# A change to a kernel

A Trainium2 kernel in raw Bass for eight cores. Each change is traced through the code before it is run; then its result is given, and at the end why.

## The inputs

The reference program's inputs, by name, type and shape, before any split over the cores:

~~~text
x: float32 [2, 1024, 256]
cond_1024: float32 [2, 256]
L0_cond_wi: float32 [256, 256]
L0_cond_ni: float32 [256]
L0_cond_wf: float32 [256, 256]
L0_cond_nf: float32 [256]
L0_cond_wg: float32 [256, 256]
L0_cond_ng: float32 [256]
L0_cond_wo: float32 [256, 256]
L0_cond_no_: float32 [256]
L0_cond_gn: float32 [256]
L0_cond_wm1: float32 [2048, 256]
L0_cond_nm1: float32 [256]
L0_cond_wm2: float32 [256, 1024]
L0_cond_nm2: float32 [1024]
L0_cond_wa0: float32 [256, 256]
L0_cond_na0: float32 [256]
L0_cond_wa1: float32 [1792, 256]
L0_cond_na1: float32 [256]
L0_cond_wa2: float32 [256, 896]
L0_cond_na2: float32 [896]
L0_cond_wa3: float32 [1536, 256]
L0_cond_ba3: float32 [1536]
L0_cond_na3: float32 [256]
L0_cond_wr: float32 [1536]
L0_cond_wa4: float32 [1536, 1536]
L0_cond_ba4: float32 [1536]
L0_cond_na4: float32 [1536]
L1_cond_Wqkv: float32 [256, 768]
L1_cond_bqkv: float32 [768]
L1_cond_Wproj: float32 [256, 256]
L1_cond_bproj: float32 [256]
L1_cond_W1: float32 [256, 1024]
L1_cond_b1: float32 [1024]
L1_cond_W2: float32 [1024, 256]
L1_cond_b2: float32 [256]
L1_cond_Wt: float32 [256, 1536]
L1_cond_bt: float32 [1536]
L1_cond_g1: float32 [256]
L1_cond_be1: float32 [256]
L1_cond_g2: float32 [256]
L1_cond_be2: float32 [256]
L2_cond_g1: float32 [256]
L2_cond_w_ada1: float32 [512, 256]
L2_cond_b_ada1: float32 [512]
L2_cond_w_qkv: float32 [768, 256]
L2_cond_b_qkv: float32 [768]
L2_cond_w_proj: float32 [256, 256]
L2_cond_b_proj: float32 [256]
L2_cond_g2: float32 [256]
L2_cond_w_ada2: float32 [512, 256]
L2_cond_b_ada2: float32 [512]
L2_cond_w_fc1: float32 [1024, 256]
L2_cond_b_fc1: float32 [1024]
L2_cond_w_fc2: float32 [256, 1024]
L2_cond_b_fc2: float32 [256]
L3_cond_norm1_w: float32 [256]
L3_cond_film1_w: float32 [256, 512]
L3_cond_film1_b: float32 [512]
L3_cond_q_w: float32 [256, 256]
L3_cond_q_b: float32 [256]
L3_cond_k_w: float32 [256, 256]
L3_cond_k_b: float32 [256]
L3_cond_v_w: float32 [256, 256]
L3_cond_v_b: float32 [256]
L3_cond_proj_w: float32 [256, 256]
L3_cond_proj_b: float32 [256]
L3_cond_norm2_w: float32 [256]
L3_cond_film2_w: float32 [256, 512]
L3_cond_film2_b: float32 [512]
L3_cond_mlp_w1: float32 [256, 1024]
L3_cond_mlp_b1: float32 [1024]
L3_cond_mlp_w2: float32 [1024, 256]
L3_cond_mlp_b2: float32 [256]
~~~

## The kernel

This version passes the check below. Parts that the changes do not touch are left out, as marked.

~~~python
from contextlib import ExitStack
import numpy as np
import concourse.bass as bass
from concourse import mybir
F32 = mybir.dt.float32
BF16 = mybir.dt.bfloat16
ACT = mybir.ActivationFunctionType
ALU = mybir.AluOpType
AX = mybir.AxisListType
NCORES, BATCHES = 8, 2
GROUP = NCORES // BATCHES
P = 128
B, L, D = 1, 1024, 256
# ... lines 14 to 17 left out
TB = L // P
# ... lines 19 to 23 left out
H, HD = 16, 16
HG = 4
NG = B * H // HG
OUT6 = 6 * D
ADA_H = 64 * ((int(D * 4.0 * 2 / 3) + 255) // 64)
BANK = 512
MAGIC = 1.5 * 2.0 ** 23
# ... lines 31 to 36 left out
ADA_IN_OUT = {"wa0": (D, D), "wa1": (D, 2 * ADA_H), "wa2": (ADA_H, D), "wa3": (D, OUT6), "wa4": (OUT6, OUT6)}
# ... lines 38 to 42 left out
WL, WL_COLS = ranges([("qkv", KD * 3 * D), ("proj", KD * D), ("up", KD * HID), ("down", KH * D)])
# ... lines 44 to 76 left out
        self.sem, self.base = sem, 0
    def upto(self, n):
        return self.sem, self.base + n
# ... lines 80 to 90 left out
class Chain:
    def __init__(self, count):
        self.sem, self.n = count.sem, 0
    def mark(self, ins):
        ins.then_inc(self.sem, 1)
        self.n += 1
    def settle(self, eng):
        eng.wait_ge(self.sem, self.n)
    def link(self, eng, ins):
        self.mark(ins)
        self.settle(eng)
# ... lines 102 to 131 left out
def condition(nc, m, S, io):
# ... lines 133 to 165 left out
    above, below = spare[0], spare[1]
# ... lines 167 to 182 left out
    def steps(tag, *names):
# ... lines 184 to 198 left out
    INS = {"wa0": row_a, "wa1": row_b, "wa2": row_a, "wa3": row_b}
    OUTS = {"wa0": row_b, "wa1": row_a, "wa2": row_b, "wa3": row_a}
# ... lines 201 to 208 left out
    with nc.Block() as block:
# ... lines 210 to 249 left out
        def _(pool):
# ... lines 251 to 258 left out
            def root(tag):
                begin(pool, tag, "rstd")
                pool.tensor_tensor(st[0:B, 2:3], st[0:B, 1:2], m.neghalf[0:B, 0:1], ALU.pow).then_inc(row_step.sem, 1)
# ... lines 262 to 264 left out
            pool.tensor_tensor(cst[:, 10:11], cst[:, 9:10], m.neghalf[:, 0:1], ALU.pow).then_inc(row_step.sem, 1)
# ... lines 266 to 271 left out
        def _(act):
# ... lines 273 to 292 left out
            def squares(tag):
                k, src, tmp = ADA_IN_OUT[tag][0], INS[tag], OUTS[tag]
                begin(act, tag, "squares")
                nc.scalar.activation(tmp[0:B, 0:k], src[0:B, 0:k], ACT.Square, accum_out=st[0:B, 0:1]).then_inc(row_step.sem, 1)
            def ints(tag):
                k = ADA_IN_OUT[tag][0]
                begin(act, tag, "ints")
                nc.scalar.activation(xT_u[:, 0:k // P, :], m.ps[:, TURN:TURN + k // P * B].rearrange("p (k b) -> p k b", b=B),
                                     ACT.Copy, bias=-MAGIC).then_inc(row_step.sem, 1)
# ... lines 302 to 328 left out
            nc.scalar.activation(m.cond_ints, m.ps[:, C_TURN:C_TURN + KD], ACT.Copy, bias=-MAGIC).then_inc(cols_ready.sem, 1)
# ... lines 330 to 425 left out
        def _(dve):
# ... lines 427 to 503 left out
            def params_out():
                begin(dve, "wa4", "out")
                dve.wait_ge(*shift_ready.upto(1))
                src = halves(m.ps[:, 0:OUT6])
# ... lines 508 to 593 left out
    S.close(rows_in=16, w_absum=len(W0_GATES), w_sums_mm=1, w_shifted=len(W0_GATES))
class RestWeights:
# ... lines 596 to 622 left out
        ch, mean = self.m.dve_chain, self.m.wmean
# ... lines 624 to 636 left out
    def shift_near(self, act):
        act.wait_ge(*self.scales.upto(1))
        for name, part, of in self.NEAR:
            i, w = W0_REST.index(name), self.raw(name)[:, self.piece(name, part, of)]
            self.nc.scalar.activation(w, w, ACT.Copy, scale=self.scale[:, i:i + 1], bias=MAGIC).then_inc(self.shifted.sem, 1)
# ... lines 642 to 656 left out
        S.close(w_absum=len(self.parts), w_sums_mm=1, w_scales=1, w_shifted=len(self.NEAR), w_shifted_far=len(self.FAR))
class LaterParams:
# ... lines 659 to 701 left out
        ch = self.m.dve_chain
# ... lines 703 to 706 left out
    def scaling(self, pool):
        pool.wait_ge(*self.scales.upto(1))
        for i in range(2):
            w = self.ada(i)[0]
            pool.tensor_tensor(w, w, self.small[:, 4 + i:5 + i].to_broadcast([P, w.shape[1]]), ALU.mult).then_inc(self.scaled.sem, 1)
# ... lines 712 to 746 left out
    def read_row(self, act, j, bank):
# ... lines 748 to 750 left out
        for h, (to, plus) in enumerate(self.targets(j)):
            ins = self.nc.scalar.activation(to, self.m.ps[0:B, bank + h * D:bank + (h + 1) * D], ACT.Copy, scale=scale, bias=plus)
        ins.then_inc(self.read.sem, 1)
# ... lines 754 to 759 left out
        mark, link = self.m.pool_chain.mark, lambda ins: self.m.pool_chain.link(pool, ins)
# ... lines 761 to 781 left out
        S.close(params_out=16)
# ... lines 783 to 806 left out
def hgrn_gates(nc, m, S, g, io):
# ... lines 808 to 814 left out
    am, rec, cq = a.f32(2, 3, CT), a.f32(2, 3, CT), a.f32(2, 3, CT)
# ... lines 816 to 818 left out
    ch = m.dve_chain
    BESIDE = 2
    REST_SUMS = 5 * BANK
    FILLS = [("rows", n) for n in range(6)] + [("row", j) for j in range(BESIDE)]
# ... lines 823 to 826 left out
    def wait_free(eng, x):
        n = slot_of[x] - 2
        if n >= 0:
            what, j = FILLS[n]
            eng.wait_ge(*{"rows": ints_ready, "row": later.read}[what].upto(j + 1))
# ... lines 832 to 835 left out
    with nc.Block() as block:
# ... lines 837 to 905 left out
        def _(pool):
# ... lines 907 to 913 left out
            for c in range(CH):
# ... lines 915 to 917 left out
                pool.tensor_tensor(rstd[:, p, :], ve[:, p, :], m.neghalf[:, 0:CT], ALU.pow).then_inc(rstd_ready.sem, 1)
# ... lines 919 to 923 left out
        def _(pe):
            def turn(c):
# ... lines 926 to 998 left out
    S.close(var_ready=CH, rstd_ready=CH, quant_ready=3 * CH, turned=6 * CH, ints_ready=6 * CH, gates_mm=T,
            gates_read=3 * T, film_ready=CH, weighted=CH + 1)
    rest.close(S)
    return later
def hgrn_scan(nc, m, S, g, later):
    chan_mm, chan_ready, scanned, back_mm, normed, var_ready, rstd_ready = S(
# ... lines 1005 to 1017 left out
    am, rec, cq, dq = a.f32(2, CT), a.f32(2, CT), a.f32(2, CT), a.f32(2, CT)
    squares = a.bf16(CT, D)
    ch = m.dve_chain
# ... lines 1021 to 1023 left out
    gn, no = m.srow[:, 3 * D:4 * D], m.srow[:, 4 * D:5 * D]
    with nc.Block() as block:
# ... lines 1026 to 1029 left out
        def _(dve):
# ... lines 1031 to 1042 left out
            for c in range(CH):
# ... lines 1044 to 1064 left out
                last.then_inc(normed.sem, 1)
                dve.wait_ge(*normed.upto(c + 1))
# ... lines 1067 to 1099 left out
        def _(pool):
# ... lines 1101 to 1104 left out
            for c in range(CH):
                p = c % 2
                for i in range(2):
                    pool.wait_ge(*var_ready.upto(2 * c + i + 1))
                    pool.tensor_tensor(rstd[:, p, :], ve[:, p, :], m.neghalf[:, 0:CT], ALU.pow).then_inc(rstd_ready.sem, 1)
# ... lines 1110 to 1114 left out
        def _(pe):
# ... lines 1116 to 1125 left out
            def to_tokens(c):
                pe.wait_ge(*scanned.upto(KD * (c + 1)))
                if c:
                    pe.wait_ge(*normed.upto(c))
# ... lines 1130 to 1145 left out
        def _(act):
            load_table(nc, m, act, ACT.Copy)
            def channels(c):
                if c >= 2:
                    act.wait_ge(*scanned.upto(KD * (c - 1)))
                for k in range(KD):
                    for j, dst in enumerate((fT, iT)):
                        act.wait_ge(*chan_mm.upto(4 * c + 2 * k + j + 1))
                        nc.scalar.activation(dst[:, c % 2, k, :], m.ps[:, j * BANK:(j + 1) * BANK],
                                             ACT.Copy).then_inc(chan_ready.sem, 1)
# ... lines 1156 to 1164 left out
    S.close(chan_mm=4 * CH, chan_ready=4 * CH, scanned=KD * CH, back_mm=CH, normed=CH, var_ready=2 * CH,
            rstd_ready=2 * CH, quant_ready=CH, turned=2 * CH, ints_ready=2 * CH, out_mm=T, out_ready=T - CT, added=CH - 1)
    later.close(S)
def turn_chunk(nc, m, pe, src, c, rows_there, turned, read, tiles=CT):
# ... lines 1169 to 1173 left out
        bank = (6 + k) * BANK
# ... lines 1175 to 1194 left out
def rows_read(nc, m, act, att, c, out_mm, out_ready, added, dq=None):
    if c >= 2:
        act.wait_ge(*added.upto(c - 1))
    for t in range(CT):
# ... lines 1199 to 1201 left out
        nc.scalar.activation(att[:, c % 2, t, :], m.ps[:, at:at + D], ACT.Copy, scale=scale).then_inc(out_ready.sem, 1)
# ... lines 1203 to 1219 left out
def residual(pool, m, att, out_ready, added, c, gate):
# ... lines 1221 to 1223 left out
    for t in range(CT):
        ins = pool.tensor_tensor(att[:, p, t, :], att[:, p, t, :], m.param(c * CT // TB, gate), ALU.mult)
        m.pool_chain.mark(ins)
    m.pool_chain.settle(pool)
    for t in range(CT):
        ins = pool.tensor_tensor(x[:, t, :], x[:, t, :], att[:, p, t, :], ALU.add)
        if t < CT - 1:
            m.pool_chain.mark(ins)
    ins.then_inc(added.sem, 1)
# ... lines 1233 to 1236 left out
def ternary_mlp(nc, m, S, io, layer):
# ... lines 1238 to 1265 left out
    am, rec, cq = a.f32(2, CT), a.f32(2, CT), a.f32(2, CT)
    hss, hve, hrstd = a.f32(HIDDEN, 1), a.f32(HIDDEN, 1), a.f32(HIDDEN, 1)
    ham, hrec, hcq, hdq = a.f32(2, 1), a.f32(2, 1), a.f32(2, 1), a.f32(SCALES, 1)
    ch = m.dve_chain
# ... lines 1270 to 1291 left out
    with nc.Block() as block:
# ... lines 1293 to 1431 left out
        def _(pool):
            link = lambda ins: m.pool_chain.link(pool, ins)
            def rows_rstd(c):
                pool.wait_ge(*var_ready.upto(c))
                pool.tensor_tensor(rstd[:, c % 2, :], ve[:, c % 2, :], m.neghalf[:, 0:CT], ALU.pow).then_inc(rstd_ready.sem, 1)
            def norm_rows(c):
# ... lines 1438 to 1446 left out
                pool.tensor_tensor(rstd2[:, p, :], ss[:, p, :], m.neghalf[:, 0:CT], ALU.pow).then_inc(rstd2_ready.sem, 1)
# ... lines 1448 to 1451 left out
            def shift_rows(c):
                rows = u[:, c % 2, :, :]
                pool.wait_ge(*film_ready.upto(c))
                pool.tensor_tensor(rows, rows, over_tiles(m.param(c * CT // TB, shift_row)), ALU.add).then_inc(weighted.sem, 1)
# ... lines 1456 to 1474 left out
            for i in range(T + LAG + 3):
                if gated and i < T:
# ... lines 1477 to 1485 left out
                    pool.tensor_tensor(hrstd[:, s, :], hve[:, s, :], m.neghalf[:, 0:1], ALU.pow).then_inc(hid_rstd.sem, 1)
# ... lines 1487 to 1551 left out
        def _(act):
            load_table(nc, m, act, ACT.Copy)
            def read_bank(dst, n, done, upto):
                act.wait_ge(*done.upto(upto))
                bank = (4 + n % 2) * BANK
                nc.scalar.activation(dst, m.ps[:, bank:bank + BANK], ACT.Copy, bias=-MAGIC).then_inc(ints_ready.sem, 1)
# ... lines 1558 to 1596 left out
            def read_out(i):
# ... lines 1598 to 1601 left out
                nc.scalar.activation(att[:, i % 4, :], m.ps[:, at:at + D], ACT.Copy, scale=hdq[:, i % SCALES, :]).then_inc(out_ready.sem, 1)
# ... lines 1603 to 1606 left out
            def high_weights():
                act.wait_ge(*raw_in.upto(16))
                nc.scalar.activation(qkv_high, qkv_raw, ACT.Copy).then_inc(w_high.sem, 1)
# ... lines 1610 to 1636 left out
    S.close(w_high=1, next_in_qkv=16, hid_scale=T, film_ready=CH - 1, row_ss=CT * n_norm, weighted=CH - 1, rstd2_ready=n_norm, var_ready=CH - 1, rstd_ready=CH - 1, quant_ready=CH - 1, turned=2 * CH,
            ints_ready=2 * CH + 2 * T, up_mm=n_up * T,
            gate_ready=T, hid_ready=T if gated else 0, hid_var=T if gated else 0, hid_rstd=T if gated else 0,
            hid_normed=T if gated else 0, hid_quant=T, hid_turned=2 * T, out_mm=T, out_ready=T, added=pool_rows, pre_ready=0 if gated else T,
            biased=0 if gated else CH)
# ... lines 1642 to 1648 left out
    S.close(stored=16)
def dense_rows(nc, m, dve, ch, c, p, hf, bn, mv, ve, rstd, var_ready, rstd_there, eps, scale, shift, centred, x=None):
# ... lines 1651 to 1654 left out
    mark, settle, link = ch.mark, lambda: ch.settle(dve), lambda i: ch.link(dve, i)
# ... lines 1656 to 1686 left out
def row_roots(pool, m, c, ve, rstd, var_there, rstd_ready, n=CT):
    pool.wait_ge(*var_there)
    pool.tensor_tensor(rstd[:, c % 2, 0:n], ve[:, c % 2, 0:n], m.neghalf[:, 0:n], ALU.pow).then_inc(rstd_ready.sem, 1)
class FirstRows:
# ... lines 1691 to 1695 left out
        self.ve, self.rstd, self.am, self.rec, self.cq, self.ss, self.rstd2 = (a.f32(1, CT) for _ in range(7))
# ... lines 1697 to 1701 left out
        self.layer, self.centred, self.quantized = layer, layer < 2, layer == 2
# ... lines 1703 to 1726 left out
    def quantize(self, nc, m, dve):
        if self.quantized:
            ch = m.dve_chain
            link = lambda i: ch.link(dve, i)
            rows, am, rec, cq = self.rows[:, 0], self.am[:, 0, :], self.rec[:, 0, :], self.cq[:, 0, :]
# ... lines 1732 to 1740 left out
    def weight(self, pool, m, weight):
# ... lines 1742 to 1745 left out
        pool.tensor_tensor(self.rstd2[:, 0, :], self.ss[:, 0, :], m.neghalf[:, 0:CT], ALU.pow).then_inc(self.rstd2_ready.sem, 1)
# ... lines 1747 to 1751 left out
    def quantize_weighted(self, nc, m, dve):
        ch = m.dve_chain
        link = lambda i: ch.link(dve, i)
        am, rec, cq, rstd2 = self.am[:, 0, :], self.rec[:, 0, :], self.cq[:, 0, :], self.rstd2[:, 0, :]
        dve.wait_ge(*self.weighted_ready.upto(1))
        link(nc.vector.tensor_reduce(am, self.weighted, AX.X, ALU.max, apply_absolute_value=True))
# ... lines 1758 to 1780 left out
def high_part(nc, m, act, high, c, k, turned, high_ready, n=CW):
    act.wait_ge(*turned.upto(2 * c + k + 1))
    nc.scalar.activation(high[:, c % 2, k, 0:n], m.ps[:, (6 + k) * BANK:(6 + k) * BANK + n], ACT.Copy).then_inc(high_ready.sem, 1)
# ... lines 1784 to 1793 left out
def later_weights(pool, m, layer):
    raw = raw_weights(m)
    for name in LATER:
        at, n = WL[name]
        src, high, low = raw[:, at:at + n], m.w[:, at:at + n], m.w[:, WL_COLS + at:WL_COLS + at + n]
        if layer == 2:
            m.pool_chain.link(pool, pool.tensor_scalar(src, src, 1.0, -1.0, ALU.min, ALU.max))
            ins = pool.tensor_scalar(high, src, MAGIC, MAGIC, ALU.add, ALU.subtract)
        else:
            ins = pool.tensor_tensor(low, src, high, ALU.subtract)
        m.pool_chain.link(pool, ins)
def attention_rows(nc, m, S, io, layer):
# ... lines 1806 to 1823 left out
    am, rec, cq = a.f32(2, CT), a.f32(2, CT), a.f32(2, CT)
# ... lines 1825 to 1827 left out
    ch = m.dve_chain
# ... lines 1829 to 1835 left out
    with nc.Block() as block:
        @block.sync
        def _(sp):
# ... lines 1839 to 1841 left out
            def write_pair(c, pair):
                for half, (src, done) in enumerate(zip(halves, (qk_high, qk_low))):
                    sp.wait_ge(*done.upto(4 * c + 2 * (pair + 1)))
                    sp.dma_start(io["qk"][half, pair::2, :, c * CW:(c + 1) * CW].rearrange("b p n -> p b n"),
                                 src[:, c, pair::2, :]).then_inc(qk_out[pair].sem, 16)
# ... lines 1847 to 1849 left out
            sp.wait_ge(*stacks.preset.upto(2))
# ... lines 1851 to 1857 left out
        def _(dve):
# ... lines 1859 to 1894 left out
            def qk_outputs(c):
                for n, i in enumerate(QK_ORDER):
# ... lines 1897 to 1899 left out
                    src = m.ps[:, i * BANK:(i + 1) * BANK] if dense else qf[:, i, :]
                    nc.vector.scalar_tensor_tensor(q_low[c][i], src, qk_bias[i], q_high[c][i], ALU.add,
                                                   ALU.subtract).then_inc(qk_low.sem, 1)
            def v_outputs(c):
# ... lines 1904 to 1906 left out
                for t in range(CT):
                    dve.wait_ge(*v_mm.upto(2 * c + t // 2 + 1))
                    psv = m.ps[:, 4 * BANK + t * D:4 * BANK + (t + 1) * D]
                    if dense:
                        ins = nc.vector.tensor_tensor(m.v[:, c * CT + t, :], psv, vb, ALU.add)
                    else:
                        ins = nc.vector.scalar_tensor_tensor(m.v[:, c * CT + t, :], psv, dq[:, p, t:t + 1], vb, ALU.mult, ALU.add)
                    ins.then_inc(v_ready.sem, 1)
# ... lines 1915 to 1936 left out
        def _(act):
# ... lines 1938 to 1949 left out
            def scale_rows(c):
# ... lines 1951 to 1953 left out
                nc.scalar.activation(dq_row[:, c % 2, :], m.ps[:, 6 * BANK:7 * BANK], ACT.Copy).then_inc(dq_ready.sem, 1)
# ... lines 1955 to 1959 left out
            for c in range(CH):
                p = c % 2
                for n, i in enumerate(QK_ORDER):
                    if dense:
                        act.wait_ge(*qk_mm.upto(4 * c + n + 1))
                        src = m.ps[:, i * BANK:(i + 1) * BANK]
                    else:
                        act.wait_ge(*scaled.upto(4 * c + n + 1))
                        src = qf[:, i, :]
                    nc.scalar.activation(q_high[c][i], src, ACT.Identity, bias=qk_bias[i]).then_inc(qk_high.sem, 1)
# ... lines 1970 to 1974 left out
        def _(pe):
            def turn(c):
# ... lines 1977 to 1984 left out
                for t in range(CT):
                    mm = nc.tensor.matmul(m.ps[:, 6 * BANK + t * P:6 * BANK + (t + 1) * P], dq[:, c % 2, t:t + 1].to_broadcast([P, P]),
                                          m.ident[:, :], start=True, stop=True)
                mm.then_inc(dq_mm.sem, 1)
            def qk_products(c):
                p = c % 2
                pe.wait_ge(*(low_ready if dense else high_ready).upto(2 * (c + 1)))
                for n, i in enumerate(QK_ORDER):
# ... lines 1993 to 2000 left out
                    if n == (1 if dense else 3) and c + 1 < CH:
                        turn(c + 1)
# ... lines 2003 to 2016 left out
            turn(0)
# ... lines 2018 to 2025 left out
    S.close(var_ready=CH - 1, rstd_ready=CH - 1, film_ready=CH - 1, turned=2 * CH, high_ready=2 * CH, low_ready=2 * CH if dense else 0, qk_mm=4 * CH,
            qk_high=4 * CH, qk_low=4 * CH, v_mm=2 * CH, v_ready=T, dq_mm=0 if dense else CH, dq_ready=0 if dense else CH,
            scaled=0 if dense else 4 * CH, qk_out0=32 * CH, qk_out1=32 * CH, cols_in=16 if layer == 1 else 0,
            rows_in=ROW_LOADS, film_in=16 * B)
SHIFT = 3 * HD
# ... lines 2031 to 2033 left out
AHEAD = TB // CT * (B - 1)
SLOTS = 3
HALF = L // 2
NH = 2 * NG
TQ = HALF // P
UNITS = HG * TQ * 2
STEP_UNITS = UNITS // TB
STEP_ORDER = (("keys", 0), "tile", ("keys", 1), ("values", 0), "tile", "tile", ("values", 1), "tile")
OUT_STEP = 2
FIRST_UNITS = HG * TQ
FIRST_PAIRS = FIRST_UNITS // 2
# ... lines 2045 to 2048 left out
FIRST_FILLS = ("pair",) * 2 + ("unit",) + ("unit", "unit", "pair") * (FIRST_PAIRS - 2) + ("unit",) * 3
def place(h):
    i = h // 2
    return i // (H // HG), i % (H // HG), h % 2
class Stacks:
    def __init__(self, m, S, io):
        a = Arena(m.arena)
        a.at = 2 * T * D
        self.q, self.k = a.bf16(STACKS, HG // 2, L), a.bf16(STACKS, HG // 2, L)
        self.key_words = m.arena[:, 2 * T * D + STACK_WORDS // 2:2 * T * D + STACK_WORDS]
        self.arrived = S(*(f"stack_in{i}" for i in range(STACKS)))
        self.preset, self.first_in = S("preset", "first_in")
        self.io = io
    def load(self, sp, i):
        b, hg, _ = place(2 * i)
        cols = slice(b * L, (b + 1) * L)
        self._queries(sp, i % STACKS, hg, slice(0, L), cols, self.arrived[i % STACKS])
        self._keys(sp, i % STACKS, hg, slice(0, L), cols, self.arrived[i % STACKS])
    def load_first_keys(self, sp, c):
        cols = slice(c * HALF, (c + 1) * HALF)
        self._keys(sp, 0, place(0)[1], cols, cols, self.first_in)
    def load_first_queries(self, sp, c):
        cols = slice(c * HALF, (c + 1) * HALF)
        self._queries(sp, 0, place(0)[1], cols, cols, self.arrived[0] if c else self.first_in)
    def _rows(self, half, blk, hg, odd, cols):
        rows = self.io["qk"][half, blk + hg // 2, 64 * (hg % 2):64 * (hg % 2) + 64, cols]
        return rows.rearrange("(j two p) n -> two p j n", two=2, p=HD)[odd]
    def _queries(self, sp, s, hg, to, cols, arrived):
        for odd in range(2):
            for r, half in enumerate((0, 0, 1)):
                at = HALF_ROWS * odd + r * HD
                sp.dma_start(self.q[at:at + HD, s, :, to], self._rows(half, 0, hg, odd, cols)).then_inc(arrived.sem, 16)
    def _keys(self, sp, s, hg, to, cols, arrived):
        for odd in range(2):
            for r, half in enumerate((0, 1, 0)):
                at = HALF_ROWS * odd + r * HD
                sp.dma_start(self.k[at:at + HD, s, :, to], self._rows(half, 2, hg, odd, cols)).then_inc(arrived.sem, 16)
    def clear(self, pool):
        for odd in range(2):
            pool.memset(self.key_words[HALF_ROWS * odd + 32:HALF_ROWS * (odd + 1), :], TWO_ONES).then_inc(self.preset.sem, 1)
def attention(nc, m, S, io, layer):
    s_mm, maxed, neg_ready, max_turned, max_read = S("s_mm", "maxed", "neg_ready", "max_turned", "max_read")
    row_in = S(*(f"row_in{i}" for i in range(2)))
    st_mm, exped, pv_mm, ot_ready, o_turned, normed, v_copied, ones_set = S(
# ... lines 2093 to 2099 stand in the diff
    stack_in, q_st, k_st = stacks.arrived, stacks.q, stacks.k
    a = Arena(m.arena)
    v = a.f32(T, D)
    o_rows = a.f32(T, D)
    a.at += STACK_WORDS
    v_st = a.f32(2, TB, HG, 32)
    prob = a.f32(SLOTS, HG, HALF)
    o_t = a.f32(2, HALF)
    maxes, neg = a.f32(2, UNITS // 2, 2), a.f32(2, UNITS // 2)
    max_t, first_max_t = a.bf16(2, P), a.bf16(HALF)
# ... lines 2110 to 2115 stand in the diff
    ch = m.dve_chain
    steps = NH * TB
    units = FIRST_UNITS + (NH - 1) * UNITS
    def first_col(pair, odd):
        return (2 * (pair // TQ) + odd) * TQ + pair % TQ
    def unit_at(u):
        if u < FIRST_UNITS:
            return 0, first_col(*divmod(u, 2)), 1
        h, n = divmod(u - FIRST_UNITS, UNITS)
        two, half, odd = n // 4, n // 2 % 2, n % 2
        return h + 1, (2 * (two // TQ) + odd) * TQ + two % TQ, half
    def last_of(h):
        return FIRST_UNITS + h * UNITS
    fills = {step: [] for step in range(-1, steps)}
    done, last_turn = 0, steps
    for step in fills:
        upto = min(FIRST_UNITS + STEP_UNITS * (step + 1) + AHEAD_UNITS, units)
        if step == last_turn:
            fills[step].append(("turn", NH - 1))
        for u in range(done, upto):
            fills[step].append(("unit", u))
            h, n = divmod(u - FIRST_UNITS, UNITS)
            if u >= FIRST_UNITS and n + 1 == (TURN_BEHIND if h else 2):
                fills[step].append(("turn", h))
# ... lines 2140 to 2142 left out
        if step % TB == OUT_STEP and step > TB:
            fills[step].append(("out", step // TB - 1))
# ... lines 2145 to 2148 left out
    ring = [x for step in range(-1, steps) for x in fills_of(step)] + [("out", NH - 1)]
    slot_of = {x: n for n, x in enumerate(ring)}
    def rows_of(h):
        return 16 * (HG * (h // 2) + 2 if h % 2 == 0 else HG * (h // 2 + 1))
# ... lines 2153 to 2158 left out
    def ring_bank(x):
        return RING[slot_of[x] % len(RING)] * BANK
    def first_shifts(eng, odd):
        eng.dma_start(q_st[shift_row(odd), 0, :, 0:HALF], first_max_t[odd:HG:2, :]).then_inc(row_in[0].sem, 16)
    with nc.Block() as block:
        @block.sync
        def _(sp):
            def load_maxima(h):
                s, q = h // 2 % STACKS, h % 2
                sp.wait_ge(*max_read.upto(h + 1))
                if h == 0:
                    first_shifts(sp, 0)
                for j in range(HG if h else 0):
                    sp.dma_start(q_st[shift_row(j), s, j // 2, q * HALF:(q + 1) * HALF],
                                 max_t[j * TQ:(j + 1) * TQ, q, :]).then_inc(row_in[q].sem, 16)
            stacks.load_first_queries(sp, 1)
            stacks.load(sp, 1)
            for h in range(NH):
                load_maxima(h)
                i = h // 2 + 2
                if h % 2 == 0 and i < NG:
                    if h == 0:
                        sp.wait_ge(*qk_out1.upto(0))
                    if i >= STACKS:
                        sp.wait_ge(*st_mm.upto(4 * TB * (i - STACKS + 1)))
                    stacks.load(sp, i)
        @block.gpsimd
        def _(pool):
            pool.wait_ge(*negated.upto(1))
            pool.memset(v_st, 0.0).then_inc(ones_set.sem, 1)
# ... lines 2189 to 2198 stand in the diff
                b, hg, _ = place(2 * i)
                if i >= 2:
                    pool.wait_ge(*pv_mm.upto(2 * TB * (i - 1)))
                for t in range(TB):
                    ins = pool.tensor_copy(v_st[:, i % 2, t, :, 0:HD],
                                           v[:, b * TB + t, hg * HG * HD:(hg + 1) * HG * HD].rearrange("p (j d) -> p j d", j=HG))
# ... lines 2205 to 2217 stand in the diff
                if x[0] == "turn":
                    pe.wait_ge(*neg_ready.upto(x[1] + 1))
                    if x[1] == 0:
                        for t in range(TQ):
                            mm = nc.tensor.transpose(m.ps[0:HG, bank + t * P:bank + (t + 1) * P], neg[:, 0, t::TQ], m.ident[:, :])
                        mm.then_inc(max_turned.sem, 1)
                        return
                    nc.tensor.transpose(m.ps[0:HG * TQ, bank:bank + P], neg[:, x[1] % 2, :], m.ident[:, :]).then_inc(max_turned.sem, 1)
                    return
                h, col, half = unit_at(x[1])
                i = h // 2
# ... lines 2229 to 2233 left out
            def row_scores(h, col, half, bank):
                s, j, q = h // 2 % STACKS, col // TQ, TQ * (h % 2) + col % TQ
# ... lines 2236 to 2238 left out
            def spread(pair):
                if pair >= 2:
                    pe.wait_ge(*pair_read.upto(pair - 1))
                for n in range(2):
                    if n and pair == 0:
                        pe.wait_ge(*negated.upto(1))
                    for odd in range(2):
                        bank, col = (2 + 2 * (pair % 2) + odd) * BANK, first_col(pair, odd)
                        j, t = divmod(col, TQ)
# ... lines 2248 to 2252 left out
            def key_scores(step, r):
                h, t = step // TB, step % TB
# ... lines 2255 to 2257 left out
                if step:
                    pe.wait_ge(*exped.upto(2 * (step - 1) + r + 1))
# ... lines 2260 to 2265 left out
            def values(step, r):
                h, t = step // TB, step % TB
                if r == 0:
                    if t == 0:
                        if h % 2 == 0:
                            pe.wait_ge(*v_copied.upto(h // 2 + 1))
                        if h:
                            pe.wait_ge(*ot_ready.upto(h))
                    pe.wait_ge(*exped.upto(2 * step + 2))
                cols = slice(r * HALF // 2, (r + 1) * HALF // 2)
                for j in range(HG):
                    mm = nc.tensor.matmul(m.ps[32 * j:32 * j + 32, PV_BANK + cols.start:PV_BANK + cols.stop], v_st[:, h // 2 % 2, t, j, :],
                                          prob[:, step % SLOTS, j, cols], start=(t == 0 and r == 0), stop=(t == TB - 1 and r == 1))
                if r:
                    mm.then_inc(pv_mm.sem, 1)
            def turn_outputs(h, bank):
                pe.wait_ge(*ot_ready.upto(h + 1))
                for t in range(TQ):
                    at = bank + t * P
                    mm = nc.tensor.transpose(m.ps[:, at:at + P], o_t[:, h % 2, t * P:(t + 1) * P], m.ident[:, :])
                mm.then_inc(o_turned.sem, 1)
# ... lines 2287 to 2292 left out
                    for odd in range(2):
                        warm_half(odd, (2 + odd) * BANK, n)
            keep_warm(nc, m, PV_BANK // BANK, WARM_FIRST[layer])
            pe.wait_ge(*stacks.first_in.upto(16 * 3 * LOADS // 2))
            tiles, pair = list(early), 0
            for what in FIRST_FILLS:
                if what == "pair":
                    spread(pair)
                    pair += 1
                else:
                    x = tiles.pop(0)
# ... lines 2304 to 2310 stand in the diff
                    warm_halves(*(HALF,) * WARM_TURN)
                fill(x)
                warm_halves(HALF, HALF // 2)
            pe.wait_ge(*pair_read.upto(FIRST_PAIRS))
            for step in range(steps):
                tiles = fills_of(step)
                for what in STEP_ORDER:
                    if what == "tile":
                        if tiles:
                            fill(tiles.pop(0))
                    elif what[0] == "keys":
                        key_scores(step, what[1])
                    elif step:
                        values(step - 1, what[1])
# ... lines 2325 to 2329 left out
            for r in range(2):
                values(steps - 1, r)
            keep_warm(nc, m, 2, WARM_END)
            fill(("out", NH - 1))
        @block.vector
        def _(dve):
            def tile_max(x):
                if x[0] != "unit":
# ... lines 2338 to 2340 left out
                bank = ring_bank(x)
                dve.wait_ge(*s_mm.upto(u + 1))
                if h == 0:
                    dve.wait_ge(*pair_read.upto(u // 2 + 1))
                    more = above[:, u // 2, u % 2, :]
                    nc.vector.tensor_tensor_reduce(more, m.ps[:, bank:bank + BANK], more, 1.0, LOWEST, ALU.add, ALU.max,
                                                   accum_out=maxes[:, 0, col, 0:1]).then_inc(maxed.sem, 1)
                    return
                nc.vector.tensor_reduce(maxes[:, h % 2, col, half:half + 1], m.ps[:, bank:bank + BANK], AX.X, ALU.max).then_inc(maxed.sem, 1)
                if u == units - 1:
                    negate(h)
                elif h >= 2 and u == last_of(h - 1):
                    negate(h - 1)
            def negate(h):
                dve.wait_ge(*maxed.upto(last_of(h)))
                if h >= 2:
                    dve.wait_ge(*max_turned.upto(h - 1))
                nc.vector.tensor_reduce(neg[:, h % 2, :], maxes[:, h % 2, :, :] if h else maxes[:, 0, :, 0:1], AX.X, ALU.max, negate=True).then_inc(neg_ready.sem, 1)
            def normalize(h):
                b, hg, q = place(h)
                dve.wait_ge(*o_turned.upto(h + 1))
                bank = ring_bank(("out", h))
                src = m.ps[:, bank:bank + BANK].rearrange("p (t j d) -> p t j d", t=TQ, j=HG)
# ... lines 2364 to 2371 stand in the diff
            for n, x in enumerate(early):
                if n == FIRST_UNITS:
# ... lines 2374 to 2388 stand in the diff
            def exps(step):
                for r in range(2):
                    act.wait_ge(*st_mm.upto(2 * step + r + 1))
                    if step >= SLOTS and r == 0:
                        act.wait_ge(*pv_mm.upto(step - SLOTS + 1))
                    nc.scalar.activation(prob[:, step % SLOTS, 2 * r:2 * r + 2, :].rearrange("p j n -> p (j n)"),
                                         m.ps[:, (2 + 2 * r) * BANK:(4 + 2 * r) * BANK], ACT.Exp, scale=scale).then_inc(exped.sem, 1)
            def read_outputs(h):
                act.wait_ge(*pv_mm.upto(TB * (h + 1)))
                if h >= 2:
                    act.wait_ge(*o_turned.upto(h - 1))
                nc.scalar.activation(o_t[:, h % 2, :], m.ps[:, PV_BANK:PV_BANK + HALF], ACT.Copy).then_inc(ot_ready.sem, 1)
            def read_maxima(h):
                act.wait_ge(*max_turned.upto(h + 1))
                if h >= 2:
                    act.wait_ge(*row_in[h % 2].upto(rows_of(h - 2)))
                bank = ring_bank(("turn", h))
                if h == 0:
                    nc.scalar.activation(first_max_t[0:HG, :], m.ps[0:HG, bank:bank + HALF], ACT.Copy).then_inc(max_read.sem, 1)
                    act.wait_ge(*max_read.upto(1))
# ... lines 2409 to 2414 stand in the diff
                nc.scalar.activation(m.w[:, at:at + n], raw_weights(m)[:, at:at + n], ACT.Copy).then_inc(w_high.sem, 1)
            load_table(nc, m, act, ACT.Exp)
            for pair in range(FIRST_PAIRS):
                act.wait_ge(*pair_mm.upto(pair + 1))
                bank = (2 + 2 * (pair % 2)) * BANK
                nc.scalar.activation(above[:, pair, :, :].rearrange("p j n -> p (j n)"), m.ps[:, bank:bank + L], ACT.Relu).then_inc(pair_read.sem, 1)
            act.wait_ge(*qk_out1.upto(0))
            for x in early:
                if x[0] == "turn":
                    read_maxima(x[1])
            for step in range(steps):
                exps(step)
# ... lines 2427 to 2432 stand in the diff
                    high_piece(step - TB)
# ... lines 2434 to 2440 stand in the diff
def quantize_outputs(nc, m, dve, c):
    mark, link = m.dve_chain.mark, lambda i: m.dve_chain.link(dve, i)
    o, u = m.o[:, c * CT:(c + 1) * CT, :], m.v[:, c * CT:(c + 1) * CT, :]
    am, scale, dq = (m.out_scales[:, i, c, :] for i in range(3))
    link(nc.vector.tensor_reduce(am, o, AX.X, ALU.max, apply_absolute_value=True))
    mark(nc.vector.tensor_scalar(dq, am, 1e-5, m.wmean[:, 1:2], ALU.max, ALU.mult))
    link(nc.vector.tensor_scalar(am, am, 1e-5, 1.0 / 127, ALU.max, ALU.mult))
    link(nc.vector.reciprocal(scale, am))
    for t in range(CT):
        last = nc.vector.tensor_scalar(u[:, t, :], o[:, t, :], scale[:, t:t + 1], MAGIC, ALU.mult, ALU.add)
        if t < CT - 1:
            mark(last)
    return last
def projection(nc, m, S, layer):
# ... lines 2455 to 2462 left out
    ch = m.dve_chain
# ... lines 2464 to 2466 left out
    with nc.Block() as block:
        @block.vector
        def _(dve):
            def rows(c):
# ... lines 2471 to 2476 left out
                if c >= AHEAD:
                    quantize_outputs(nc, m, dve, c).then_inc(quant_ready.sem, 1)
# ... lines 2479 to 2509 left out
        def _(pool):
            following.root(m, pool)
            for n in range(CT // 2, T // 2):
                tiles = slice(2 * n, 2 * n + 2)
                pool.wait_ge(*scaled_out.upto(n + 1 if dense else n - CT // 2 + 1))
                m.pool_chain.mark(pool.tensor_tensor(m.X[:, tiles, :], m.X[:, tiles, :], product[:, tiles, :], ALU.add))
        @block.scalar
        def _(act):
            load_table(nc, m, act, ACT.Copy)
# ... lines 2519 to 2526 left out
            for t in range(0 if dense else CT, 0 if dense else T):
                act.wait_ge(*out_mm.upto(t // 2 * 2 + 2))
                at = out_bank(t // CT, t % CT)
                done = nc.scalar.activation(product[:, t, :], m.ps[:, at:at + D], ACT.Copy,
# ... lines 2531 to 2534 left out
        def _(pe):
            def turn(c):
# ... lines 2537 to 2545 left out
                else:
                    turn_chunk(nc, m, pe, m.v[:, c * CT:(c + 1) * CT, :], c, quant_ready.upto(c - AHEAD + 1) if c >= AHEAD else None, turned, high_ready)
# ... lines 2548 to 2565 left out
    S.close(turned=2 * CH, high_ready=2 * CH, low_ready=2 * CH if dense else 0, quant_ready=0 if dense else CH - AHEAD, out_mm=T, scaled_out=(T if dense else T - CT) // 2)
def dense_mlp(nc, m, S, io, layer):
# ... lines 2568 to 2577 left out
    ch = m.dve_chain
# ... lines 2579 to 2598 left out
    with nc.Block() as block:
# ... lines 2600 to 2670 left out
        def _(pool):
# ... lines 2672 to 2679 left out
            for c in range(CH + 1):
                if 1 <= c < CH:
                    row_roots(pool, m, c, ve, rstd, var_ready.upto(c), rstd_ready)
                if c:
# ... lines 2684 to 2686 left out
                    pool.tensor_tensor(x, x, over_tiles(bias((c - 1) * CT // TB)), ALU.add).then_inc(biased.sem, 1)
# ... lines 2688 to 2694 left out
        def _(pe):
            def turn(c):
# ... lines 2697 to 2729 left out
        def _(act):
# ... lines 2731 to 2751 left out
            def weight_scaling(which):
                act.wait_ge(*w_scales.upto(1))
                for i in which:
                    nc.scalar.activation(raw_parts[i], raw_parts[i], ACT.Copy, scale=wscale[:, i:i + 1]).then_inc(w_scaled.sem, 1)
# ... lines 2756 to 2765 left out
    S.close(var_ready=CH - 1, rstd_ready=CH - 1, film_ready=CH - 1, turned=2 * CH, high_ready=2 * CH, low_ready=2 * CH, up_mm=KH * CH,
            gelu_ready=KH * CH, hid_high=KH * CH, hid_low=KH * CH, out_mm=T, out_ready=T - CT, gated=CT, biased=CH)
    if prepares:
        S.close(w_absum=n_w, w_sums_mm=1, w_scales=1, w_shifted=n_w, **{f"next_in_{n}": 16 for n in WL})
def wide_rows(nc, m, S, io):
# ... lines 2771 to 2786 left out
    ch = m.dve_chain
# ... lines 2788 to 2804 left out
    with nc.Block() as block:
# ... lines 2806 to 2809 left out
        def _(dve):
            def take_own():
                for r in range(GROUP):
                    x, flag = m.X[:, r * OT:(r + 1) * OT, :], m.own_flags[:, r:r + 1]
                    if r == 0:
                        ins = nc.vector.tensor_scalar(m.own, x, flag, None, ALU.mult)
                    else:
                        ins = nc.vector.scalar_tensor_tensor(m.own, x, flag, m.own, ALU.mult, ALU.add)
# ... lines 2818 to 2831 left out
            def qk_lows(c):
                for k in range(KD):
                    dve.wait_ge(*qk_high.upto(KD * c + k + 1))
                    src, bias, halves = qk_part(c, k)
                    nc.vector.scalar_tensor_tensor(halves[1], src, bias, halves[0], ALU.add, ALU.subtract).then_inc(qk_low.sem, 1)
# ... lines 2837 to 2873 left out
        def _(act):
            load_table(nc, m, act, ACT.Copy)
            def weight_high(name):
                act.wait_ge(*raw_in[name].upto(16))
                nc.scalar.activation(part(name), raw_part(name), ACT.Copy).then_inc(w_high.sem, 1)
# ... lines 2879 to 2883 left out
            def qk_highs(c):
                for k in range(KD):
                    act.wait_ge(*qk_mm.upto(KD * c + k + 1))
                    src, bias, halves = qk_part(c, k)
                    nc.scalar.activation(halves[0], src, ACT.Identity, bias=bias).then_inc(qk_high.sem, 1)
# ... lines 2889 to 2896 left out
        def _(pe):
            def turn(c):
# ... lines 2899 to 2930 left out
    S.close(var_ready=CH, rstd_ready=CH, film_ready=CH, turned=KD * n, high_ready=KD * n, low_ready=KD * n, qk_mm=KD * n,
            qk_high=KD * n, qk_low=KD * n, v_mm=2 * CH, v_ready=CT // 2 * CH, v_halved=CH - 1, rows_in=ROW_LOADS, film_in=16 * B, w_high=len(LATER),
            **{f"next_in_{n}": 16 for n in LATER})
def wide_attention(nc, m, S, layer):
    scores_mm, neg_ready, exped, p_turned, p_high, p_low, pv_mm, normed = S(
# ... lines 2936 to 2943 left out
    neg, total, rec = a.f32(2, 1), a.f32(4, 1), a.f32(2, 1)
    assert a.at <= RAW_AT
    scale = D ** -0.5
    ch = m.dve_chain
    PAIRS = ((0, 0), (0, 1), (1, 0))
    with nc.Block() as block:
# ... lines 2950 to 2958 left out
        def _(pe):
            def scores(g):
                if g >= 2:
                    pe.wait_ge(*exped.upto(g - 1))
# ... lines 2963 to 2968 left out
            def turn(g):
                pe.wait_ge(*exped.upto(g + 1))
# ... lines 2971 to 2976 left out
            def values(g):
# ... lines 2978 to 2980 left out
                if g >= 2:
                    pe.wait_ge(*normed.upto(g - 1))
                at = (6 + g % 2) * BANK
                pairs = [((high, low)[i][:, g % 2, t, :], m.v_halves[l][:, t, :]) for t in range(TB) for i, l in PAIRS]
                split_products(nc, m.ps[:, at:at + D], pairs).then_inc(pv_mm.sem, 1)
# ... lines 2986 to 2995 left out
        def _(dve):
            def row_max(g):
                dve.wait_ge(*scores_mm.upto(g + 1))
                if g >= 2:
                    dve.wait_ge(*exped.upto(g - 1))
# ... lines 3001 to 3007 left out
            def normalize(g):
                ch.link(dve, nc.vector.reciprocal(rec[:, g % 2, :], total[:, g % 4, :]))
                dve.wait_ge(*pv_mm.upto(g + 1))
                at = (6 + g % 2) * BANK
                nc.vector.tensor_scalar(m.o[:, g, :], m.ps[:, at:at + D], rec[:, g % 2, :], None, ALU.mult).then_inc(normed.sem, 1)
# ... lines 3013 to 3021 left out
        def _(act):
            load_table(nc, m, act, ACT.Exp)
            def exp(g):
# ... lines 3025 to 3027 left out
                if g >= 4:
                    act.wait_ge(*normed.upto(g - 3))
                nc.scalar.activation(prob[:, g % 2, :], m.ps[:, 2 * (g % 2) * BANK:2 * (g % 2 + 1) * BANK], ACT.Exp, scale=scale,
                                     bias=neg[:, g % 2, :], accum_out=total[:, g % 4, :]).then_inc(exped.sem, 1)
            def high_of(g):
                act.wait_ge(*p_turned.upto(g + 1))
                if g >= 2:
                    act.wait_ge(*pv_mm.upto(g - 1))
                nc.scalar.activation(high[:, g % 2, :, :].rearrange("p t n -> p (t n)"), m.ps[:, 4 * BANK:6 * BANK],
                                     ACT.Copy).then_inc(p_high.sem, 1)
# ... lines 3038 to 3042 left out
    S.close(scores_mm=OT, neg_ready=OT, exped=OT, p_turned=OT, p_high=OT, p_low=OT, pv_mm=OT, normed=OT, v_halved=2)
# ... lines 3044 to 3050 left out
    ch = m.dve_chain
# ... lines 3052 to 3080 left out
    S.close(turned=KD, high_ready=KD, low_ready=KD, out_mm=1)
# ... lines 3082 to 3089 left out
    ch = m.dve_chain
# ... lines 3091 to 3100 left out
        bank = j % UP_BANKS * BANK
# ... lines 3102 to 3157 left out
    S.close(turned=KD, high_ready=KD, low_ready=KD, up_mm=KH, gelu_ready=KH, hid_high=KH, hid_low=KH, out_mm=OT, biased=1)
# ... lines 3159 to 3186 left out
        m.ps = ctx.enter_context(nc.psum_tensor("ps", [P, 8 * BANK], F32))
        m.param = lambda b, i: m.prow[:, (b * PMAX + i) * D:(b * PMAX + i + 1) * D]
        S = Counts(nc, ctx)
        m.dve_chain, m.act_chain, m.pool_chain, m.pe_chain = (Chain(c) for c in S("dve_chain", "act_chain", "pool_chain", "pe_chain"))
# ... lines 3191 to 3262 left out
~~~

## The check

Each version is built for the chip and then run in the instruction-level simulator with its race detector on. The run must end, and the outputs must be finite and agree with the reference within bounds. A version can fail by a data race, a semaphore race, a deadlock, NaN or inf, wrong values, a read of memory that it has not written, or a refusal by the build. The simulator fills memory that was never written with NaN and refuses most reads of bytes that still belong to an earlier tile.

## Change 1, to the kernel above

~~~diff
--- before.py
+++ after.py
@@ -2093,7 +2093,7 @@
         "st_mm", "exped", "pv_mm", "ot_ready", "o_turned", "normed", "v_copied", "ones_set")
     w_high, = S("w_high")
     pair_mm, pair_read, qk_out1 = S("pair_mm", "pair_read", "qk_out1")
-    negated, = S("negated")
+    negated, out_copied = S("negated", "out_copied")
     high_pieces = [(name, WL[name][0] + at, BANK) for name in LATER for at in range(0, WL[name][1], BANK)] if layer == 1 else []
     later_in = dict(zip(LATER, S(*(f"next_in_{n}" for n in LATER))))
     stacks = Stacks(m, S, io)
@@ -2110,6 +2110,8 @@
     rec = a.f32(2, TQ, HG)
     above = a.f32(FIRST_PAIRS, 2, HALF)
     minus_k = a.bf16(HG // 2, HALF)
+    def turned_copy(h):
+        return above[:, h % 2, 0, :]
     assert a.at <= RAW_AT + WL["proj"][0]
     m.o = o_rows
     scale = HD ** -0.5
@@ -2189,10 +2191,24 @@
             pool.wait_ge(*ones_set.upto(1))
             pool.memset(v_st[:, :, :, :, HD:HD + 1], 1.0).then_inc(ones_set.sem, 1)
             pool.wait_ge(*ones_set.upto(2))
+            def normalize(h):
+                b, hg, q = place(h)
+                pool.wait_ge(*out_copied.upto(h + 1))
+                src = turned_copy(h).rearrange("p (t j d) -> p t j d", t=TQ, j=HG)
+                tile = b * TB + q * TQ
+                for t in range(TQ):
+                    dst = o_rows[:, tile + t, hg * HG * HD:(hg + 1) * HG * HD].rearrange("p (j d) -> p j d", j=HG)
+                    ins = pool.tensor_tensor(dst, src[:, t, :, 0:HD], src[:, t, :, HD:HD + 1].to_broadcast([P, HG, HD]), ALU.divide)
+                    if t < TQ - 1:
+                        m.pool_chain.mark(ins)
+                ins.then_inc(normed.sem, 1)
             for i in range(NG):
                 if i == 2:
                     add_output_bias(pool, m, layer)
+                    normalize(0)
                 if i == 3:
+                    normalize(1)
+                    normalize(2)
                     if layer == 1:
                         pool.wait_ge(*w_high.upto(len(high_pieces)))
                     later_weights(pool, m, layer)
@@ -2205,13 +2221,15 @@
                     if t < TB - 1:
                         m.pool_chain.mark(ins)
                 ins.then_inc(v_copied.sem, 1)
+            for h in range(NG - 1, NH - 1):
+                normalize(h)
         @block.tensor
         def _(pe):
             def fill(x):
                 n, bank = slot_of[x], ring_bank(x)
                 if n >= len(RING):
                     what, j = ring[n - len(RING)]
-                    pe.wait_ge(*{"unit": maxed, "turn": max_read, "out": normed}[what].upto(j + 1))
+                    pe.wait_ge(*{"unit": maxed, "turn": max_read, "out": out_copied}[what].upto(j + 1))
                 if x[0] == "out":
                     turn_outputs(x[1], bank)
                     return
@@ -2304,7 +2322,7 @@
                     fill(x)
                     if pair == FIRST_PAIRS:
                         warm_halves(HALF, HALF // 2)
-                    elif x[1] % 2 == 0:
+                    else:
                         warm_half(0, PV_BANK, HALF)
             for x in tiles:
                 if x[0] == "turn":
@@ -2364,8 +2382,7 @@
                 ch.link(dve, nc.vector.reciprocal(rec[:, q, :, :], src[:, :, :, HD]))
                 tile = b * TB + q * TQ
                 dst = o_rows[:, tile:tile + TQ, hg * HG * HD:(hg + 1) * HG * HD].rearrange("p t (j d) -> p t j d", j=HG)
-                nc.vector.tensor_tensor(dst, src[:, :, :, 0:HD], rec[:, q, :, :].unsqueeze(3).to_broadcast([P, TQ, HG, HD]),
-                                        ALU.mult).then_inc(normed.sem, 1)
+                ch.mark(nc.vector.tensor_tensor(dst, src[:, :, :, 0:HD], rec[:, q, :, :].unsqueeze(3).to_broadcast([P, TQ, HG, HD]), ALU.mult))
             dve.wait_ge(*stacks.first_in.upto(16 * 3 * LOADS // 2))
             whole = HALF_ROWS + SHIFT
             nc.vector.tensor_scalar(minus_k[0:whole, :, :], k_st[0:whole, 0, :, HALF:L], -1.0, None, ALU.mult).then_inc(negated.sem, 1)
@@ -2374,15 +2391,8 @@
                     negate(0)
                 tile_max(x)
             for step in range(steps):
-                if step % TB == OUT_STEP + 1 and step > TB:
-                    normalize(step // TB - 1)
                 for x in fills_of(step):
                     tile_max(x)
-                if AHEAD and layer == 2 and step == steps - TB + OUT_STEP + 2:
-                    dve.wait_ge(*normed.upto(NH // B))
-                    dve.wait_ge(*v_copied.upto(NG // B))
-                    for c in range(AHEAD):
-                        ch.mark(quantize_outputs(nc, m, dve, c))
             normalize(NH - 1)
         @block.scalar
         def _(act):
@@ -2409,6 +2419,14 @@
                     first_shifts(act, 1)
                     return
                 nc.scalar.activation(max_t[0:HG * TQ, h % 2, :], m.ps[0:HG * TQ, bank:bank + P], ACT.Copy).then_inc(max_read.sem, 1)
+            def copy_outputs(h):
+                act.wait_ge(*o_turned.upto(h + 1))
+                if h == 0:
+                    act.wait_ge(*maxed.upto(FIRST_UNITS))
+                if h >= 2:
+                    act.wait_ge(*normed.upto(h - 1))
+                bank = ring_bank(("out", h))
+                nc.scalar.activation(turned_copy(h), m.ps[:, bank:bank + BANK], ACT.Copy).then_inc(out_copied.sem, 1)
             def high_piece(i):
                 name, at, n = high_pieces[i]
                 act.wait_ge(*later_in[name].upto(16))
@@ -2427,6 +2445,8 @@
                 for x in fills_of(step):
                     if x[0] == "turn":
                         read_maxima(x[1])
+                    elif x[0] == "out":
+                        copy_outputs(x[1])
                 if step % TB == 0 and step:
                     read_outputs(step // TB - 1)
                 if 0 <= step - TB < len(high_pieces):
@@ -2434,7 +2454,7 @@
             read_outputs(NH - 1)
     loads = [len([i for i in range(NG) if i % STACKS == s]) for s in range(STACKS)]
     S.close(s_mm=units, maxed=units, pair_mm=FIRST_PAIRS, pair_read=FIRST_PAIRS, negated=1, neg_ready=NH, max_turned=NH, max_read=NH, st_mm=2 * steps,
-            exped=2 * steps, pv_mm=steps, ot_ready=NH, o_turned=NH, normed=NH, v_copied=NG, preset=2, ones_set=2,
+            exped=2 * steps, pv_mm=steps, ot_ready=NH, o_turned=NH, normed=NH - 1, out_copied=NH - 1, v_copied=NG, preset=2, ones_set=2,
             row_in0=rows_of(NH - 2), row_in1=rows_of(NH - 1), w_high=len(high_pieces),
             **{f"next_in_{n}": 16 for n in LATER if layer == 1},
             first_in=16 * 3 * LOADS // 2, **{f"stack_in{s}": loaded(s, n) for s, n in enumerate(loads)})
~~~

### Trace

1. The hunks, in order.
- H1: new semaphore `out_copied` beside `negated`.
- H2: `turned_copy(h)` names `above[:, h % 2, 0, :]`; no new space.
- H3: Pool gains `normalize(h)`: reads `turned_copy`, writes `o_rows`, increments `pool_chain` and `normed`; called at `i == 2` (h=0) and `i == 3` (h=1, 2).
- H4: Pool calls `normalize` for h=3..6 after its loop; the PE's ring wait for "out" changes from `normed` to `out_copied`.
- H5: `elif x[1] % 2 == 0` becomes `else`, so more warm matmuls into `PV_BANK`.
- H6: DVE's `normalize` marks `dve_chain` instead of `normed`.
- H7: DVE loses its per-step `normalize` and the AHEAD quantisation; only `normalize(NH - 1)` stays.
- H8, H9: ACT gains `copy_outputs(h)`, called for "out" entries.
- H10: `normed=NH - 1, out_copied=NH - 1` in `S.close`.

2. Constants. B=1, L=1024, P=128 give TB=8; NG=4, NH=8, HALF=512, TQ=4, FIRST_UNITS=16, FIRST_PAIRS=8, steps=64. `AHEAD = TB // CT * (B - 1)` is 0.

3. Does H7 drop work that layer 2 needs? The removed block begins `if AHEAD and layer == 2`, and AHEAD is 0, so it never ran. `projection` quantises for `c >= AHEAD`, meaning every c. The waits removed with it, on `normed` and `v_copied`, never ran either.

4. Counts. "out" entries are added for `step % TB == OUT_STEP and step > TB`: steps 10, 18, 26, 34, 42, 50, 58, giving h=0..6. The ring adds ("out", 7), which the PE fills at the end and which is in no step's fills. ACT therefore copies 7 times and `out_copied` reaches 7. Pool normalises 0; 1, 2; then `range(3, 7)`: seven increments of `normed`. Both agree with the close. h=7 is left to DVE, which waits `o_turned.upto(8)`; nothing printed waits for an eighth `normed`. `place(7)` is hg=3, q=1: tiles 4..7, columns 192..255, disjoint from h=6 (tiles 0..3).

5. Is `above` free when ACT overwrites it? Its first users are ACT's Relu and DVE's `tensor_tensor_reduce`, which reads and writes `more` and increments `maxed`. `copy_outputs(0)` runs `act.wait_ge(*maxed.upto(FIRST_UNITS))`. `unit_at` gives head 0 exactly for u<16, and DVE takes units in order, so all sixteen uses are finished. `copy_outputs(1)` writes `above[:, 1, 0, :]` with no such wait of its own, but ACT passed the wait at step 10, ahead of step 18. The tile's tail may lie over raw qkv words, as the assert allows up to `WL["proj"][0]`. The printed SP block issues only stack and maxima loads, and `later_weights` and `high_piece` use LATER names. LATER's definition is left out, though the assert's bound fits its starting at proj.

6. Reuse of the two copies. h=2 rewrites slot 0 and waits `normed.upto(1)`, normalize(0); h=3 waits 2; h=6 waits 5, normalize(4). The slot is always the one h-2 read. Only the fourth divide of each normalize increments `normed`; are the first three finished too? The Trainium skill states that a Q7 core starts instruction N+1 only after its own share of N, and that an instruction completes when all eight cores are done. The fourth's completion therefore covers the others. Their outputs are disjoint tiles and each reads only `src`, so there is no dependency between Pool cores among the four.

7. Who wrote what Pool reads? `turn_outputs` transposes four 128×128 blocks, filling the bank's 512 columns; ACT copies all of them, then increments `out_copied`, on which Pool waits for h+1. The view `(t j d)` is 4·4·32; divides read d=0..15 and d=16. Column 16 comes from `v_st[..., HD:HD + 1]` set to 1.0, so it is a sum of exponentials, positive in ordinary data. The rest of `v_st` is memset to 0. No unwritten byte is met.

8. Legality. Pool has no PSUM access by the Trainium skill; both operands are in `above` and the output is in `o_rows`, all SBUF f32. The broadcast is [P, 4, 1] to [P, 4, 16]. `ALU.divide` in a Pool `tensor_tensor` is new among the printed lines, which show `pow`, `mult`, `add` and `subtract` there; the Trainium skill does not say whether Pool takes divide. ACT reading a PSUM bank as f32 is ordinary.

9. Ring bank. PE refills an "out" bank after `out_copied.upto(j + 1)`, the completion of ACT's only read. DVE no longer reads those banks for h<7. No bank is shared between engines without order.

10. Can ACT and PE block each other? At step 10 ACT runs `exps(10)`, then the copy. The PE issues keys 0, one tile, keys 1, and so on. A tile before keys 1 would block only if it needed an "out" from the same step, and it is the first tile, so any such "out" is from an earlier step. ACT finished step 9's work without needing keys of step 10. `turn_outputs(0)` needs `ot_ready` 1, from `read_outputs(0)` at ACT step 8, which needs `pv_mm` 8, issued in PE step 8. ACT handles turns and outs in `fills_of` order, the PE's order.

11. Pool against ACT and PE. i=0 and i=1 do not wait on `pv_mm`. At i=2 normalize(0) needs step 10, then `pv_mm` 16, PE step 16. `copy_outputs(2)` at step 26 needs `normed` 1: free. At i=3 normalize(1) and (2) need the copies at steps 18 and 26; the second needs only `normed` 1. `copy_outputs(3)` at step 34 needs `normed` 2 and `copy_outputs(4)` at step 42 needs 3, both before `later_weights`. `copy_outputs(5)` at step 50 needs normalize(3), behind `w_high`, `later_weights` and `pv_mm` 32. `w_high` comes from ACT's pieces at steps from 8 on. PE already needs `v_copied` 4 for h=6, step 48, behind the same `w_high` wait, so the pieces end earlier. `v_copied` 3 is needed at step 32, after i=2. No cycle closes.

12. H5. FIRST_FILLS has units 0..12 before `pair` reaches 8, then three with `warm_halves`. Even units 0 and 12 already warmed, so the new matmuls at odd units lie inside the same window. They write `PV_BANK`, which ACT reads only after `values` restarts it with `start=(t == 0 and r == 0)`. The body of `warm_half` is left out; its arguments are unchanged.

13. Semaphore order. `normed` is incremented only by Pool in this block, `out_copied` only by ACT, and the `pool_chain` marks are counted in `n`, so a later `settle` waits for them. The number of semaphores in use cannot be formed here; one more is small.

14. Weighing. No fault follows from the printed lines. The riskiest new access is ACT's overwrite of `above`, closed by `maxed.upto(FIRST_UNITS)` for the first copy and `normed.upto(h - 1)` afterwards. What remains is the build accepting divide on Pool and the extra semaphore. The forecast is a pass.

Verdict before the run: it passes the check (chance of passing: 82 in 100).

### Result

The version was refused by the build.

~~~text
AssertionError: tensor_tensor on nc.gpsimd: divide with in0 dt.float32, in1 dt.float32 and out dt.float32 has no Pool-engine datapath: with a floating-point out the Pool engine runs only pow, or add, subtract and mult on floating-point inputs (neuron-cc: NCC_IBIR766 "the Pool engine only supports pow/add/subtract/mult for float TensorTensor", or NCC_IXCG966 / NCC_IXCG083 when in0 is a 32- or 64-bit integer); use nc.vector.tensor_tensor
  line 3217, in <lambda>: lambda: attention(nc, m, S, io, 1),
  line 2187, in attention: @block.gpsimd
  line 2208, in _: normalize(0)
  line 2201, in normalize: ins = pool.tensor_tensor(dst, src[:, t, :, 0:HD], src[:, t, :, HD:HD + 1].to_broadcast([P, HG, HD]), ALU.divide)
~~~

## Trying a fix

The build refuses `ALU.divide` in the Pool `tensor_tensor`: with float32 inputs and output, Pool runs only pow, add, subtract and mult. The change brought the line in with Pool's `normalize(h)`. The message comes from its first call, `normalize(0)`, at line 2208; line 2201 is the divide. Step 8 named this risk and left it open. The repair must keep the work on Pool and form the quotient from allowed operations. `m.neghalf` supplies the exponent -0.5, so a pow and a square turn each of the 16 sums in column `HD` of the copy into its reciprocal, and four multiplies follow. Both new results need a `link` before their reader. They stay in the copy, which ACT rewrites only after `normed`. No other printed Pool instruction divides.

~~~diff
--- before.py
+++ after.py
@@ -2196,8 +2196,11 @@
                 pool.wait_ge(*out_copied.upto(h + 1))
                 src = turned_copy(h).rearrange("p (t j d) -> p t j d", t=TQ, j=HG)
+                sums = turned_copy(h).rearrange("p (n d) -> p n d", n=TQ * HG)[:, :, HD]
+                m.pool_chain.link(pool, pool.tensor_tensor(sums, sums, m.neghalf[:, 0:1].to_broadcast([P, TQ * HG]), ALU.pow))
+                m.pool_chain.link(pool, pool.tensor_tensor(sums, sums, sums, ALU.mult))
                 tile = b * TB + q * TQ
                 for t in range(TQ):
                     dst = o_rows[:, tile + t, hg * HG * HD:(hg + 1) * HG * HD].rearrange("p (j d) -> p j d", j=HG)
-                    ins = pool.tensor_tensor(dst, src[:, t, :, 0:HD], src[:, t, :, HD:HD + 1].to_broadcast([P, HG, HD]), ALU.divide)
+                    ins = pool.tensor_tensor(dst, src[:, t, :, 0:HD], src[:, t, :, HD:HD + 1].to_broadcast([P, HG, HD]), ALU.mult)
                     if t < TQ - 1:
                         m.pool_chain.mark(ins)
~~~

Only pow and mult remain in Pool's `normalize`, both already used there on float32. The sums are positive, and pow followed by a square adds only a few roundings. The two links wait on Pool's own chain, so they close no cycle; the counts of `normed` and `out_copied` stay 7, and no space is added. What can still fail is something the refusal hid: a race on `above`, the extra semaphore or a left-out line. A pass is likelier than not. Chance of passing: 77 in 100.

The patched version passed the check.

The run confirms that pow and mult build on Pool and that the outputs agree within bounds; the patched version was not run on a chip. The patch cures the fault for the check and keeps `normalize` on Pool. For each head from 0 to 6 the four divides become four multiplies, and two more Pool operations are added before them, each with a wait. The exponent -0.5 rests on the name `m.neghalf`, whose setting is left out. The other hunks were not tested alone.

## Why change 1 failed

The deciding rule comes from the build's message for `tensor_tensor`: with a floating-point output, the Pool engine runs only `pow`, or `add`, `subtract` and `mult` on floating-point inputs. Before the change no printed line on Pool formed a quotient. DVE's `normalize` took a `reciprocal` and multiplied by it, and the printed Pool `tensor_tensor` lines kept to the permitted operators.

On a chip. The build refuses this version, so no program exists and nothing reaches a chip.

The trace in hindsight. Step 8 met the deciding line and left it undecided. It noted that `ALU.divide` in a Pool `tensor_tensor` was "new among the printed lines" and passed on; step 14 then named it as a remaining risk and still forecast a pass. That forecast is what was wrong: it assumed that the build would accept an operator that no printed line showed on Pool. The printed code leaned the other way: every Pool `tensor_tensor` printed in the first version uses `pow`, `mult`, `add` or `subtract`, and roots are formed with `m.neghalf` and `ALU.pow`. That is a hint, and the complete list comes from the message.

The data flow traced in step 7 is supported by the printed lines. Step 6 rests on the Trainium skill's account of cores starting the next instruction after their own share; the patched version keeps four operations there, now multiplies, with the one increment of `normed` on the last. The deadlock and ring-bank steps name no fault. The patched version leaves the ring-bank lines and the waits between engines unchanged, and adds only waits of Pool on its own chain.

To carry over. When a change moves elementwise arithmetic from VectorE to Pool, check the operator of each `tensor_tensor` against what Pool runs there for floating-point outputs: `pow`, and on floating-point inputs also `add`, `subtract` and `mult`, with `divide` refused. The list is the one for `tensor_tensor`: the printed `later_weights` uses `ALU.min` and `ALU.max` in a Pool `tensor_scalar`.
